# A change to a kernel

A Trainium2 kernel in raw Bass. Each change is traced through the code before it is run; then its result is given, and at the end why.

## The inputs

From the reference program:

~~~python
kernel_name = 'mk_seq_preln_d4_jaxref_r8_a78c78'
~~~

The reference program's inputs, by name, type and shape:

~~~text
L0_attn_x: float32 [16, 256, 128]
L0_attn_Wq: float32 [128, 1024]
L0_attn_Wk: float32 [128, 1024]
L0_attn_Wv: float32 [128, 1024]
L0_attn_Wg: float32 [128, 1024]
L0_attn_Wo: float32 [1024, 128]
L0_attn_w1: float32 [128, 342]
L0_attn_w2: float32 [128, 342]
L0_attn_w3: float32 [342, 128]
L0_attn_g_attn: float32 [128]
L0_attn_g_ffn: float32 [128]
L0_ffn_weight: float32 [128, 128]
L0_ffn_bias: float32 [128]
L1_attn_Wq: float32 [128, 128]
L1_attn_bq: float32 [128]
L1_attn_Wk: float32 [128, 128]
L1_attn_bk: float32 [128]
L1_attn_Wv: float32 [128, 128]
L1_attn_bv: float32 [128]
L1_attn_Wo: float32 [128, 128]
L1_attn_bo: float32 [128]
L1_ffn_wg: float32 [128, 8]
L1_ffn_w1: float32 [8, 128, 512]
L1_ffn_b1: float32 [8, 512]
L1_ffn_w2: float32 [8, 512, 128]
L1_ffn_b2: float32 [8, 128]
L2_attn_Wq: float32 [128, 128]
L2_attn_Wk: float32 [128, 128]
L2_attn_Wv: float32 [128, 128]
L2_attn_Wo: float32 [128, 128]
L2_ffn_ln1_g: float32 [128]
L2_ffn_ln1_b: float32 [128]
L2_ffn_w1: float32 [512, 128]
L2_ffn_b1: float32 [512]
L2_ffn_ln2_g: float32 [512]
L2_ffn_ln2_b: float32 [512]
L2_ffn_w2: float32 [128, 512]
L2_ffn_b2: float32 [128]
L3_attn_ln_gamma: float32 [128]
L3_attn_ln_beta: float32 [128]
L3_attn_W_in: float32 [128, 512]
L3_attn_b_in: float32 [512]
L3_attn_conv_w: float32 [4, 256]
L3_attn_conv_b: float32 [256]
L3_attn_W_x: float32 [256, 96]
L3_attn_W_dt: float32 [64, 256]
L3_attn_b_dt: float32 [256]
L3_attn_A_log: float32 [256, 16]
L3_attn_D: float32 [256]
L3_attn_W_out: float32 [256, 128]
L3_attn_b_out: float32 [128]
L3_ffn_router_w: float32 [128, 8]
L3_ffn_router_b: float32 [8]
L3_ffn_w1: float32 [8, 128, 512]
L3_ffn_b1: float32 [8, 512]
L3_ffn_w2: float32 [8, 512, 128]
L3_ffn_b2: float32 [8, 128]
L3_ffn_ln_g: float32 [128]
L3_ffn_ln_b: float32 [128]
~~~

## The kernel

This version passes the check below. Parts that the changes do not touch are left out, as marked.

~~~python
from contextlib import ExitStack
import concourse.bass as bass
import numpy as np
from concourse import mybir
F32 = mybir.dt.float32
BF16 = mybir.dt.bfloat16
I32 = mybir.dt.int32
U32 = mybir.dt.uint32
ALU = mybir.AluOpType
ACT = mybir.ActivationFunctionType
AXX = mybir.AxisListType.X
ds = bass.ds
P = 128
SEQ = 256
NSEQ = 16
NTILE = NSEQ * SEQ // P
# ... lines 17 to 52 left out
def constants():
# ... lines 54 to 82 left out
    rope = np.zeros((HD, RH, SEQ), np.float32)
# ... lines 84 to 96 left out
EARLY = 8
def load(nc, g):
# ... lines 99 to 101 left out
    sig = Signals(nc, "load")
    sb = Space(nc, "load")
    st = sb("st", [P, EARLY, 6])
# ... lines 105 to 108 left out
    with nc.Block() as block:
# ... lines 110 to 129 left out
        def _(dve):
            dve.wait_ge(g.x_loaded[0], 16)
            for t in range(EARLY):
                dve.bn_stats(st[:, t, :], g.x[:, t * P:(t + 1) * P]).then_inc(stats, 1)
            dve.wait_ge(stats, EARLY)
            for t in range(EARLY):
                dve.bn_aggr(g.mv[:, 2 * t:2 * t + 2], st[:, t, :]).then_inc(aggr, 1)
    sb.close()
    sig.close()
class Norm:
    def __init__(self, g, sb, sig, eps2=None):
# ... lines 141 to 146 left out
    def vector(self, dve):
        g = self.g
        var = g.mv[:, :].rearrange("p (t k) -> p t k", k=2)[:, :, 1]
# ... lines 150 to 169 left out
def mean_of(g, tile):
    return g.mv[:, ds(tile * 2, 1)]
def scale_of(col, tile):
    return col[:, ds(tile, 1)]
class Finish:
    def __init__(self, g, sb, sig, n=2):
        self.g = g
        self.st = [sb(f"fin_st{u}", [P, 2, 6]) for u in range(n)]
        self.mv = [sb(f"fin_mv{u}", [P, 4]) for u in range(n)]
        self.st_ready, self.mv_ready = sig("fin_st", n), sig("fin_mv", n)
    def vector(self, dve, u, i, s, x_ready):
        g = self.g
        wait_apart(dve, g, x_ready, i + 1)
        for h in range(2):
            ins = dve.bn_stats(self.st[u][:, h, :], g.x[:, ds(s * (2 * P) + h * P, P)])
        ins.then_inc(self.st_ready[u], 1)
        wait_apart(dve, g, self.st_ready[u], i + 1)
        for h in range(2):
            ins = dve.bn_aggr(self.mv[u][:, 2 * h:2 * h + 2], self.st[u][:, h, :])
        ins.then_inc(self.mv_ready[u], 1)
        dve.wait_ge(self.mv_ready[u], i + 1)
        dve.tensor_copy(g.mv[:, ds(s * 4, 4)], self.mv[u][:, :])
def gla(nc, g):
    sb, sig = Space(nc, "gla"), Signals(nc, "gla")
# ... lines 194 to 196 left out
    R = range(2)
# ... lines 198 to 215 left out
    st = mid[1][:, 0:NTILE * 6].rearrange("p (t k) -> p t k", k=6)
# ... lines 217 to 342 left out
    var = g.mv[:, :].rearrange("p (t k) -> p t k", k=2)[:, :, 1]
    def dve_statistics(dve, n):
# ... lines 345 to 347 left out
        for t in tiles:
            dve.bn_stats(st[:, t, :], g.x[:, t * P:(t + 1) * P]).then_inc(stats, 1)
        dve.wait_ge(stats, 4 * n + 4)
        for t in tiles:
            dve.bn_aggr(g.mv[:, 2 * t:2 * t + 2], st[:, t, :]).then_inc(aggr, 1)
# ... lines 353 to 617 left out
def swiglu(nc, g):
    sb, sig = Space(nc, "ffn"), Signals(nc, "ffn")
    U = range(2)
    st = [sb(f"st{u}", [P, 2, 6]) for u in U]
    mv = [sb(f"mv{u}", [P, 2, 2]) for u in U]
# ... lines 623 to 632 left out
    names = ["st", "mv", "m2", "ms", "rr", "hn", "hTp", "hT", "ap", "bp", "si", "m", "op", "z", "x", "fst", "fmv"]
    (st_ready, mv_ready, m2_ready, ms_ready, rr_ready, hn_ready, hT_psum, hT_ready, a_psum, b_psum, silu_ready, m_ready,
# ... lines 635 to 642 left out
    def dve_token_stats(dve, s, u):
        for h in range(2):
            ins = dve.bn_stats(st[u][:, h, :], y_of(s, h))
        ins.then_inc(st_ready, 1)
    def dve_token_moments(dve, s, u):
        wait_apart(dve, g, st_ready, s + 1)
        for h in range(2):
            ins = dve.bn_aggr(mv[u][:, h, :], st[u][:, h, :])
        ins.then_inc(mv_ready, 1)
    def dve_token_square(dve, s, u):
        if not known(s) or s > 1:
            dve.wait_ge(rr_ready, s - 1)
        dve.wait_ge(mv_ready, s + 1)
        dve.tensor_tensor(ms[u][:, :], mv[u][:, :, 0], mv[u][:, :, 0], ALU.mult).then_inc(m2_ready, 1)
    def dve_token_power(dve, s, u):
        dve.wait_ge(m2_ready, s + 1)
        dve.scalar_tensor_tensor(out=ms[u][:, :], in0=ms[u][:, :], scalar=1e-6, in1=mv[u][:, :, 1],
# ... lines 660 to 682 left out
    def dve_finish(dve, s, u):
# ... lines 684 to 688 left out
        dve.tensor_copy(g.mv[:, ds(s * 4, 4)], fmv[u][:, :])
# ... lines 690 to 884 left out
def mx_linear(nc, g):
    sb, sig = Space(nc, "mx"), Signals(nc, "mx")
    U = range(2)
# ... lines 888 to 904 left out
    with nc.Block() as block:
        @block.vector
        def _(dve):
            moments = g.mv[:, :].rearrange("p (t k) -> p t k", k=2)
# ... lines 909 to 1003 left out
def causal_attention(nc, g):
    sb, sig = Space(nc, "ca"), Signals(nc, "ca")
    U = range(2)
# ... lines 1007 to 1148 left out
    def dve_keep(dve, s, u):
        dve.wait_ge(fmv_ready, s + 1)
        dve.tensor_copy(g.mv[:, ds(s * 4, 4)], fmv[u][:, :])
# ... lines 1152 to 1202 left out
    with nc.Block() as block:
        @block.vector
        def _(dve):
            moments = g.mv[:, :].rearrange("p (t k) -> p t k", k=2)
# ... lines 1207 to 1263 left out
GT = 4
# ... lines 1265 to 1272 left out
def router(nc, g, name, w, bias, by_weight, cap, queue):
    sb, sig = Space(nc, name), Signals(nc, name)
    U = range(2)
# ... lines 1276 to 1329 left out
    with nc.Block() as block:
        @block.vector
        def _(dve):
            moments = g.mv[:, :].rearrange("p (t k) -> p t k", k=2)
# ... lines 1334 to 1449 left out
            for b in range(STEPS):
# ... lines 1451 to 1465 left out
                with nc.allow_low_precision(reason="up to three times a power of two is exact"):
# ... lines 1467 to 1659 left out
def experts(nc, g, name, w1, b1, w2, b2, last, cap, queue, results):
    sb, sig = Space(nc, name), Signals(nc, name)
# ... lines 1662 to 1673 left out
    st, mv = [sb(f"st{b}", [P, GT, 6]) for b in B3], [sb(f"mv{b}", [P, GT, 2]) for b in B3]
# ... lines 1675 to 1681 left out
    names = ["part", "joint", "sum", "st", "mv", "ve", "rs", "nmr", "n", "scaled", "x", "xb"]
    (part_ready, joint_ready, sum_ready, st_ready, mv_ready, ve_ready, rs_ready, nmr_ready, n_ready, scaled_ready,
# ... lines 1684 to 1687 left out
    with nc.Block() as block:
# ... lines 1689 to 1840 left out
        def _(dve):
# ... lines 1842 to 1875 left out
            def moments(i):
                dve.wait_ge(sum_ready, i + 1)
                if i >= 3:
                    dve.wait_ge(mv_ready, i - 2)
                for t in range(GT):
                    ins = dve.bn_stats(st[i % 3][:, t, :], acc[i % 3][:, t, :] if last else g.x[:, column(i, t)])
                ins.then_inc(st_ready, 1)
            def gathered(i):
                dve.wait_ge(st_ready, i + 1)
                if last and i >= 3:
                    dve.wait_ge(nmr_ready, i - 2)
                for t in range(GT):
                    at = 2 * (i * GT + t)
                    ins = dve.bn_aggr(mv[i % 3][:, t, :] if last else g.mv[:, at:at + 2], st[i % 3][:, t, :])
                ins.then_inc(mv_ready, 1)
            def variance(i):
                dve.wait_ge(mv_ready, i + 1)
                if i >= 3:
                    dve.wait_ge(rs_ready, i - 2)
                dve.tensor_scalar(ve[i % 3][:, :], mv[i % 3][:, :, 1], LN_EPS, None, ALU.add).then_inc(ve_ready, 1)
            def shifts(i):
# ... lines 1897 to 1899 left out
                dve.scalar_tensor_tensor(out=nmr[i % 3][:, :], in0=mv[i % 3][:, :, 0], scalar=-1.0, in1=rs[i % 3][:, :],
# ... lines 1901 to 1921 left out
def experts1(nc, g):
    experts(nc, g, "e1", g.e1_w1, g.e1_b1, g.e1_w2, g.e1_b2, False, CAP1, g.queue1, g.results1)
# ... lines 1924 to 1927 left out
RH, HD = 16, 8
RP = RH // 2
# ... lines 1930 to 1944 left out
def rope_attention(nc, g):
    sb, sig = Space(nc, "ra"), Signals(nc, "ra")
# ... lines 1947 to 1950 left out
    R = range(3)
# ... lines 1952 to 1957 left out
    v = [sb(f"v{k}", [P, 2, RH, 32]) for k in R]
# ... lines 1959 to 1963 left out
    rinv = sb("rinv", [P, 2, RH])
# ... lines 1965 to 2001 left out
    def pe_maxima(pe, n, k, p, a):
        if p == 0 and a == 0:
            pe.wait_ge(copied, n * 64 + 64)
        if p or not first(n):
            pe.wait_ge(mx_ready, n * RH + (2 * p + a - 1))
# ... lines 2007 to 2019 left out
    def pe_scores(pe, s, k, p, a):
        if p == 0 and a == 0:
            pe.wait_ge(neg_ready, s + 1)
        if p or not first(s):
            pe.wait_ge(p_ready, s * RH + (2 * p + a - 1))
# ... lines 2025 to 2031 left out
    def pe_context(pe, s, k, m):
        pe.wait_ge(p_ready, s * RH + (4 * m + 4))
# ... lines 2034 to 2134 left out
    def dve_maxima(dve, n, p):
        for a in range(2):
            dve.wait_ge(m_psum, n * RH + (2 * p + a + 1))
            dve.tensor_reduce(mx[:, :, a, p], halves(MX[a]), AXX, ALU.max).then_inc(mx_ready, 1)
    def dve_offsets(dve, n):
        dve.wait_ge(mx_ready, n * RH + RH)
# ... lines 2141 to 2151 left out
    def dve_divided(dve, s):
        dve.wait_ge(ct_psum, s + 1)
        views = [PR[t][:, :].rearrange("p (h d) -> p h d", h=RH) for t in range(2)]
# ... lines 2155 to 2158 left out
        for t in range(2):
            ins = dve.tensor_tensor(cn[:, t, :].rearrange("p (h d) -> p h d", h=RH), views[t][:, :, 0:HD],
                                    rinv[:, t, :].unsqueeze(2).broadcast_to([P, RH, HD]), ALU.mult)
# ... lines 2162 to 2202 left out
    def act_values(act, n, k):
# ... lines 2204 to 2206 left out
        act.activation(v[k][:, :, :, 0:HD], PR[0][:, 256:512].rearrange("p (a h d) -> p a h d", a=2, h=RH),
# ... lines 2208 to 2211 left out
    def act_exp(act, s, p):
        for a in range(2):
            act.wait_ge(s_psum, s * RH + (2 * p + a + 1))
# ... lines 2215 to 2258 left out
    with nc.Block() as block:
        @block.sync
        def _(sp):
            def spread(n, k):
# ... lines 2263 to 2270 left out
                if n >= 3:
                    sp.wait_ge(s_psum, (n - 2) * RH)
# ... lines 2273 to 2283 left out
        def _(dve):
            moments = g.mv[:, :].rearrange("p (t k) -> p t k", k=2)
# ... lines 2286 to 2314 left out
def ternary_mlp(nc, g):
    sb, sig = Space(nc, "tm"), Signals(nc, "tm")
    U = range(2)
# ... lines 2318 to 2337 left out
    (var_ready, rs_ready, sum2_ready, rs2_ready, rs12_ready, scales_ready, part_ready, sum_psum, unit_ready, wq_ready,
     w_ready, fold_psum, fold_ready, xn_ready, xT_psum, xT_ready, h_psum, a_ready, sq_ready, half_ready, a2_ready, w2_psum,
# ... lines 2340 to 2347 left out
    def dve_norm_inner(dve, part):
        tiles = tiles_of[part]
        mean, var = [g.mv[:, :].rearrange("p (t k) -> p t k", k=2)[:, tiles, j] for j in range(2)]
# ... lines 2351 to 2356 left out
    def dve_norm_outer(dve, part):
        tiles = tiles_of[part]
        mean = g.mv[:, :].rearrange("p (t k) -> p t k", k=2)[:, tiles, 0]
# ... lines 2360 to 2384 left out
    def dve_folded(dve):
# ... lines 2386 to 2389 left out
        dve.memset(w2g[:, :, P:W2], 1.0).then_inc(w_ready, 1)
    def pe_folds(pe):
        pe.wait_ge(w_ready, 1)
# ... lines 2393 to 2501 left out
    def dve_keep(dve, s, u):
# ... lines 2503 to 2507 left out
        dve.tensor_copy(g.mv[:, ds(s * 4, 4)], fmv[u][:, :])
# ... lines 2509 to 2536 left out
    with nc.Block() as block:
        @block.vector
        def _(dve):
            var = g.mv[:, :].rearrange("p (t k) -> p t k", k=2)[:, :, 1]
# ... lines 2541 to 2579 left out
        @block.scalar
        def _(act):
            act.wait_ge(scales_ready, 1)
            act_normalised(act, 0, 0)
            act_tokens(act, 0, 0)
            act_normalised(act, 1, 1)
            act.wait_ge(fold_ready, 1)
            act_hidden(act, 0, 0)
            act_tokens(act, 1, 1)
            act_squares(act, 0, 0)
            act.wait_ge(scales_ready, 2)
            act_normalised(act, 2, 0)
            for s in range(2):
                act_step(act, s, s)
            with act.Fori(1, NSEQ // 2 - 2) as i:
                for u in U:
                    act_step(act, i * 2 + u, u)
            for s in range(NSEQ - 4, NSEQ):
                act_step(act, s, s % 2, s + 1 <= last, s + 2 <= last, s + 3 <= last)
        @block.tensor
        def _(pe):
            pe.wait_ge(part_ready, 1)
            pe.matmul(g.pb[7][:, 0:2], g.ones[:, :], part[:, :], start=True, stop=True).then_inc(sum_psum, 1)
            pe_tokens(pe, 0, 0)
            pe_folds(pe)
            pe_hidden(pe, 0, 0)
            pe_tokens(pe, 1, 1)
            for s in range(2):
                pe_step(pe, s, s)
            with pe.Fori(1, NSEQ // 2 - 1) as i:
                for u in U:
                    pe_step(pe, i * 2 + u, u)
            for s in range(NSEQ - 2, NSEQ):
                pe_step(pe, s, s % 2, s + 1 <= last, s + 2 <= last)
    sb.close()
    sig.close()
DI, NS, DR = 256, 16, 64
ND = DI // P
def mamba(nc, g):
    sb, sig = Space(nc, "mb"), Signals(nc, "mb")
    st, mv = sb("st", [P, 2, 6]), sb("mv", [P, 4])
    R = range(2)
    RH = 4
    RD = 8
    t1, t2 = sb("t1", [P, NTILE]), sb("t2", [P, NTILE])
    rs1, mrs, mrs12 = sb("rs1", [P, NTILE]), sb("mrs", [P, NTILE]), sb("mrs12", [P, NTILE])
    win = sb("win", [P, 2 * DI])
    win4 = sb("win4", [P, 4, DI])
    bin_ = sb("bin", [P, 4])
    cum, edge, conv_all = sb("cum", [P, ND, 4]), sb("edge", [P, ND, 4]), sb("conv_all", [P, ND])
    half_b = sb("half_b", [P, 4])
    A = sb("A", [P, ND, NS])
    xn = sb("xn", [P, 2, P])
    xT = sb("xT", [P, SEQ + 3])
    cv = sb("cv", [P, ND, SEQ])
    rs = sb("rs", [P, ND, SEQ])
    e1, e2 = sb("e1", [P, ND, SEQ]), sb("e2", [P, ND, SEQ])
    uc = [sb(f"uc{k}", [P, ND, SEQ]) for k in R]
    gr = [sb(f"gr{k}", [P, ND, SEQ]) for k in R]
    xd = sb("xd", [P, SEQ])
    top, mid = sb("top", [P, SEQ], BF16), sb("mid", [P, SEQ], BF16)
    bc = [sb(f"bc{k}", [P, SEQ], BF16) for k in R]
    sel = sb("sel", [P, NS], BF16)
    rest = sb("rest", [P, SEQ])
    W_dx = sb("W_dx", [P, ND, P])
    W_dt = sb("W_dt", [P, DI])
    z, az = sb("z", [P, ND, SEQ]), sb("az", [P, ND, SEQ])
    delta = [sb(f"delta{k}", [P, ND, SEQ]) for k in R]
    duT = [sb(f"duT{k}", [P, 2, DI]) for k in R]
    bT = [sb(f"bT{k}", [P, 2, NS]) for k in R]
    w = [sb(f"w{k}", [P, 2, DI]) for k in range(RH)]
    dA = [sb(f"dA{k}", [P, ND, SEQ]) for k in range(RD)]
    hs = [sb(f"hs{k}", [P, 2, ND, SEQ]) for k in R]
    hc = [sb(f"hc{k}", [P, 2, ND, SEQ]) for k in R]
    yy = g.xT[:, 2 * DI:4 * DI].rearrange("p (c t) -> p c t", c=ND)
    yT = g.xT[:, 0:2 * DI].rearrange("p (h d) -> p h d", h=2)
    prep, a_ready, bin_psum = sig("prep"), sig("aready"), sig("binp")
    win_ready, taps_ready, cum_ready, bin_ready = sig("win"), sig("taps"), sig("cum"), sig("bin")
    conv_ready = sig("conv")
    sum_ready, rs_ready, sum2_ready, rs2_ready = sig("nsum"), sig("nrs"), sig("nsum2"), sig("nrs2")
# ... lines 2660 to 2671 stand in the diff
        return isinstance(s, int) and s == 0
    def stats(part):
        tiles = slice(0, 2) if part == 0 else slice(2, NTILE)
        return tiles, g.mv[:, :].rearrange("p (t k) -> p t k", k=2)[:, tiles, :]
    def dve_norm(dve, part):
        tiles, both = stats(part)
        mean, var = both[:, :, 0], both[:, :, 1]
        dve.wait_ge(rs_ready, part + 1)
        dve.tensor_tensor(t2[:, tiles], var, g.rs[:, tiles], ALU.mult).then_inc(sum2_ready, 1)
        dve.wait_ge(sum2_ready, 3 * part + 1)
        dve.tensor_tensor(t2[:, tiles], t2[:, tiles], g.rs[:, tiles], ALU.mult).then_inc(sum2_ready, 1)
        dve.wait_ge(sum2_ready, 3 * part + 2)
        dve.tensor_scalar(t2[:, tiles], t2[:, tiles], 1e-5, None, ALU.add).then_inc(sum2_ready, 1)
        dve.scalar_tensor_tensor(out=mrs[:, tiles], in0=mean, scalar=-1.0, in1=g.rs[:, tiles], op0=ALU.mult,
                                 op1=ALU.mult)
        dve.tensor_scalar(rs1[:, tiles], g.rs[:, tiles], 1.0, None, ALU.add)
        dve.wait_ge(rs2_ready, part + 1)
        dve.tensor_tensor(g.rs12[:, tiles], g.rs2[:, tiles], g.rs[:, tiles], ALU.mult).then_inc(rs12_ready, 1)
        dve.wait_ge(rs12_ready, part + 1)
        dve.scalar_tensor_tensor(out=mrs12[:, tiles], in0=mean, scalar=-1.0, in1=g.rs12[:, tiles], op0=ALU.mult,
                                 op1=ALU.mult).then_inc(scales_ready, 1)
    def pool_rs(pool, part):
        tiles, _ = stats(part)
        pool.tensor_tensor(g.rs[:, tiles], t1[:, tiles], g.neg_half[:, tiles], ALU.pow).then_inc(rs_ready, 1)
    def pool_rs2(pool, part):
        tiles, _ = stats(part)
        pool.wait_ge(sum2_ready, 3 * part + 3)
# ... lines 2699 to 2707 stand in the diff
                                     op0=ALU.mult, op1=ALU.add).then_inc(rest_ready, 1)
        if stage == 7:
            dve.wait_ge(mid_ready, s + 1)
            dve.scalar_tensor_tensor(out=bc[k][:, :], in0=mid[:, :], scalar=g.part_signs[:, 1:2], in1=rest[:, :],
                                     op0=ALU.mult, op1=ALU.add).then_inc(bc_ready, 1)
        if stage == 6:
# ... lines 2714 to 2721 stand in the diff
        for h in range(2):
            ins = act.activation(xn[:, h, :], g.x[:, ds(s * (2 * P) + h * P, P)], ACT.Identity,
                                 bias=scale_of(mrs12, s * 2 + h), scale=scale_of(g.rs12, s * 2 + h))
        ins.then_inc(xn_ready, 1)
    def act_residual(act, s):
        for h in range(2):
            x = g.x[:, ds(s * (2 * P) + h * P, P)]
            ins = act.activation(x, x, ACT.Identity, bias=scale_of(mrs, s * 2 + h), scale=scale_of(rs1, s * 2 + h))
        ins.then_inc(x0_ready, 1)
    def act_prepare(act, s, k, stage):
        if stage == 0:
            act.wait_ge(xT_psum, s + 1)
            act.activation(xT[:, 3:3 + SEQ], TB[:, 0:256], ACT.Copy).then_inc(xT_ready, 1)
        if stage == 1:
            act.wait_ge(ur_psum, s + 1)
            for c in range(ND):
                ins = act.activation(cv[:, c, :], UB[:, c * 256:(c + 1) * 256], ACT.Identity, bias=half_b[:, c:c + 1],
                                     scale=0.5)
            ins.then_inc(ub_ready, 1)
        if stage == 2:
            act.wait_ge(ub_ready, s + 1)
            act.activation(e1[:, :, :], cv[:, :, :], ACT.Tanh).then_inc(rc_ready, 1)
        if stage == 9:
            act.wait_ge(r_psum, s + 1)
            if not first(s):
                act.wait_ge(gr_ready, s)
            for c in range(ND):
                ins = act.activation(rs[:, c, :], RB[:, c * 256:(c + 1) * 256], ACT.Identity,
                                     bias=half_b[:, 2 + c:3 + c], scale=0.5)
            ins.then_inc(r_ready, 1)
            act.wait_ge(r_ready, s + 1)
            act.activation(e2[:, :, :], rs[:, :, :], ACT.Tanh).then_inc(er_ready, 1)
        if stage == 4:
            act.wait_ge(xd_psum, s + 1)
            act.activation(xd[:, :], TB[:, 256:512], ACT.Copy)
            act.activation(top[:, :], TB[:, 256:512], ACT.Copy).then_inc(xd_ready, 1)
        if stage == 5:
            act.wait_ge(rest_ready, s + 1)
            act.activation(mid[:, :], rest[:, :], ACT.Copy).then_inc(mid_ready, 1)
            act.wait_ge(d_psum, s + 1)
            for c in range(ND):
                ins = act.activation(z[:, c, :], UB[:, c * 256:(c + 1) * 256], ACT.Identity, bias=g.b_dt[:, c:c + 1])
            ins.then_inc(z_ready, 1)
        if stage == 6:
            act.wait_ge(z_ready, s + 1)
            act.activation(az[:, :, :], z[:, :, :], ACT.Abs).then_inc(az_ready, 1)
            act.wait_ge(az_ready, s + 1)
            act.activation(az[:, :, :], az[:, :, :], ACT.Exp, scale=-1.0).then_inc(ez_ready, 1)
            act.wait_ge(bT_psum, s + 1)
            act.activation(bT[k][:, :, :], halves(TB[:, 0:256])[:, :, P - NS:P], ACT.Copy).then_inc(bT_ready, 1)
            act.wait_ge(ez_ready, s + 1)
            act.activation(az[:, :, :], az[:, :, :], ACT.Ln, bias=1.0).then_inc(lz_ready, 1)
        if stage == 8:
            act.wait_ge(duT_psum, s + 1)
            act.activation(duT[k][:, :, :], TB[:, :].rearrange("p (h d) -> p h d", h=2), ACT.Copy)\
                .then_inc(duT_ready, 1)
    def pe_prepare(pe, s, k, stage):
        if stage == 0:
            pe.wait_ge(xn_ready, s + 1)
            if not first(s):
                pe.wait_ge(duT_ready, s)
            for h in range(2):
                ins = pe.transpose(TB[:, h * P:(h + 1) * P], xn[:, h, :], g.ident[:, :])
            ins.then_inc(xT_psum, 1)
        if stage == 1:
            pe.wait_ge(xT_ready, s + 1)
            if not first(s):
                pe.wait_ge(z_ready, s)
        if stage in (1, 2):
            c = stage - 1
            for tap in range(4):
                pe.matmul(UB[:, c * 256:(c + 1) * 256], win4[:, tap, c * P:(c + 1) * P], xT[:, tap:tap + SEQ],
                          start=(tap == 0), stop=False)
            ins = pe.matmul(UB[:, c * 256:c * 256 + 3], g.ident[:, :], edge[:, c, 0:3], start=False, stop=True)
            if c == ND - 1:
                ins.then_inc(ur_psum, 1)
        if stage == 9:
            for c in range(ND):
                ins = pe.matmul(RB[:, c * 256:(c + 1) * 256], win[:, DI + c * P:DI + (c + 1) * P], xT[:, 3:3 + SEQ],
                                start=True, stop=True)
            ins.then_inc(r_psum, 1)
        if stage == 4:
            pe.wait_ge(uc_ready, s + 1)
            for c in range(ND):
                ins = pe.matmul(TB[:, 256:512], W_dx[:, c, :], uc[k][:, c, :], start=(c == 0), stop=(c == ND - 1))
            ins.then_inc(xd_psum, 1)
        if stage == 5:
            pe.wait_ge(xd_ready, s + 1)
            for c in range(ND):
                ins = pe.matmul(UB[:, c * 256:(c + 1) * 256], W_dt[:, c * P:(c + 1) * P], xd[:, :],
                                start=True, stop=True)
            ins.then_inc(d_psum, 1)
        if stage == 7:
            pe.wait_ge(rest_ready, s + 1)
            for h in range(2):
                ins = pe.transpose(TB[:, h * P:(h + 1) * P], xd[:, h * P:(h + 1) * P], g.ident[:, :])
            ins.then_inc(bT_psum, 1)
        if stage == 6:
            pe.wait_ge(du_ready, s + 1)
            pe.wait_ge(bT_ready, s + 1)
            for h in range(2):
                for c in range(ND):
                    ins = pe.transpose(TB[:, h * DI + c * P:h * DI + (c + 1) * P], z[:, c, h * P:(h + 1) * P],
                                       g.ident[:, :])
            ins.then_inc(duT_psum, 1)
    def dve_scan(dve, s, n):
        dve.wait_ge(dA_ready, s * NS + (n + 1))
        dve.wait_ge(dbu_psum, s * NS + (n + 1))
        if n >= RH or not first(s):
            dve.wait_ge(hc_ready, s * (NS // 2) + (n // 2 - 1))
        dve.tensor_tensor_scan(hs[n // 2 % 2][:, n % 2, :, :].rearrange("p c t -> p (c t)"),
                               dA[n % RD][:, :, :].rearrange("p c t -> p (c t)"), DB[n % 2][:, :], 0.0,
                               ALU.mult, ALU.add).then_inc(hs_ready, 1)
    def dve_read(dve, s, grp):
        dve.wait_ge(hs_ready, s * NS + (2 * grp + 2))
        dve.wait_ge(bc_psum, s * (NS // 2) + (grp + 1))
        if grp >= 2 or not first(s):
            dve.wait_ge(y_psum, s * (NS // 2) + (grp - 1))
        dve.tensor_tensor(hc[grp % 2][:, :, :, :], hs[grp % 2][:, :, :, :],
                          RC[grp % 2][:, :].rearrange("p (n t) -> p n t", n=2).unsqueeze(2)
                          .broadcast_to([P, 2, ND, SEQ]), ALU.mult).then_inc(hc_ready, 1)
    def dve_finish(dve, s, k):
        dve.wait_ge(yb_psum, s + 1)
        if not first(s):
            dve.wait_ge(o_psum, s)
        for c in range(ND):
            ins = dve.scalar_tensor_tensor(out=yy[:, c, :], in0=uc[k][:, c, :], scalar=g.m_D[:, c:c + 1],
                                           in1=RB[:, c * 256:(c + 1) * 256], op0=ALU.mult, op1=ALU.add)
        ins.then_inc(yy_ready, 1)
    def dve_residual(dve, s):
        dve.wait_ge(o_psum, s + 1)
        dve.wait_ge(x0_ready, s + 1)
        dve.tensor_tensor(g.x[:, seq_cols(s)], RB[:, 0:256], g.x[:, seq_cols(s)], ALU.add).then_inc(x_ready, 1)
    def dve_stats(dve, s):
        wait_apart(dve, g, x_ready, s + 1)
        for h in range(2):
            ins = dve.bn_stats(st[:, h, :], g.x[:, ds(s * (2 * P) + h * P, P)])
        ins.then_inc(st_ready, 1)
    def dve_mean(dve, s):
        wait_apart(dve, g, st_ready, s + 1)
        for h in range(2):
            ins = dve.bn_aggr(mv[:, 2 * h:2 * h + 2], st[:, h, :])
        ins.then_inc(mv_ready, 1)
    def dve_keep(dve, s):
        dve.wait_ge(mv_ready, s + 1)
        dve.tensor_copy(g.mv[:, ds(s * 4, 4)], mv[:, :]).then_inc(mvs_ready, 1)
    def act_decay(act, s, k, n):
        if n >= RD or not first(s):
            act.wait_ge(hs_ready, s * NS + (n - RD + 1))
        if n == 0:
            act.wait_ge(dl_ready, s + 1)
        for c in range(ND):
# ... lines 2874 to 2881 stand in the diff
        if s or n >= RH:
            pool.wait_ge(dbu_psum, s * NS + n - RH + 1)
        for h in range(2):
            ins = pool.tensor_scalar(w[n % RH][:, h, :], duT[k][:, h, :], bT[k][:, h, n:n + 1], None, ALU.mult)
        ins.then_inc(w_ready, 1)
    def act_inputs(act, s, k, n):
        act.wait_ge(duT_ready, s + 1)
        if n >= RH or not first(s):
            act.wait_ge(dbu_psum, s * NS + (n - RH + 1))
# ... lines 2891 to 2896 stand in the diff
            pool.wait_ge(yg_ready, s - 1)
        pool.tensor_tensor(gr[k][:, :, :], e2[:, :, :], rs[:, :, :], ALU.mult).then_inc(gp_ready, 1)
        pool.wait_ge(gp_ready, s + 1)
        pool.tensor_tensor(gr[k][:, :, :], gr[k][:, :, :], rs[:, :, :], ALU.add).then_inc(gr_ready, 1)
    def pool_finish(pool, s, k):
        pool.wait_ge(yy_ready, s + 1)
        pool.wait_ge(gr_ready, s + 1)
# ... lines 2904 to 2912 stand in the diff
            for h in range(2):
                ins = pe.transpose(DB[n % 2][:, c * 256 + h * P:c * 256 + (h + 1) * P],
                                   w[n % RH][:, h, c * P:(c + 1) * P], g.ident[:, :])
        ins.then_inc(dbu_psum, 1)
    def pe_broadcast(pe, s, k, grp):
        if grp == 0:
            pe.wait_ge(bc_ready, s + 1)
        for j in range(2):
            col = 2 * grp + j
            ins = pe.matmul(RC[grp % 2][:, j * 256:(j + 1) * 256], sel[:, col:col + 1].broadcast_to([P, P]),
                            bc[k][:, :], start=True, stop=True)
        ins.then_inc(bc_psum, 1)
    def pe_sum(pe, s, grp):
        pe.wait_ge(hc_ready, s * (NS // 2) + (grp + 1))
        if grp == 0 and not first(s):
            pe.wait_ge(yT_ready, s)
        for j in range(2):
            n = 2 * grp + j
            for h in range(2):
                for c in range(ND):
                    at = h * DI + c * P
                    ins = pe.matmul(YB[:, at:at + P], hc[grp % 2][:, j, c, h * P:(h + 1) * P], g.ident[:, :],
                                    start=(n == 0 and at == 0), stop=(n == NS - 1 and at == 3 * P), is_transpose=True)
        ins.then_inc(y_psum, 1)
    def pe_channels(pe, s):
        pe.wait_ge(yT_ready, s + 1)
        if not (isinstance(s, int) and s == NSEQ - 1):
            pe.wait_ge(r_ready, s + 2)
        for c in range(ND):
            for h in range(2):
                ins = pe.transpose(RB[:, c * SEQ + h * P:c * SEQ + (h + 1) * P], yT[:, h, c * P:(c + 1) * P], g.ident[:, :])
        ins.then_inc(yb_psum, 1)
    def act_result(act, s):
        act.wait_ge(y_psum, s * (NS // 2) + NS // 2)
        if not first(s):
            act.wait_ge(yb_psum, s)
        act.activation(yT[:, :, :], YB[:, :].rearrange("p (h d) -> p h d", h=2), ACT.Copy).then_inc(yT_ready, 1)
    def pe_out(pe, s, k):
        pe.wait_ge(yg_ready, s + 1)
        for h in range(2):
            o = RB[:, h * P:(h + 1) * P]
            for c in range(ND):
                pe.matmul(o, yy[:, c, h * P:(h + 1) * P], g.W_out[:, c, :], start=(c == 0), stop=False)
# ... lines 2956 to 2965 stand in the diff
            body(eng, 0, 0, 1)
            with eng.Fori(0, NSEQ // 2 - 1) as i:
                body(eng, i * 2 + 1, 1, i * 2 + 2)
                body(eng, i * 2 + 2, 0, i * 2 + 3)
            body(eng, NSEQ - 1, 1, None)
            end(eng)
        return run
    def dve_start(dve):
        for stage in (4, 5, 7, 6):
            dve_prepare(dve, 0, 0, stage)
        dve_norm(dve, 1)
    def dve_body(dve, s, k, nxt):
        for n in range(NS):
            dve_scan(dve, s, n)
            if n == FINISH and not first(s):
                dve_finish(dve, s - 1, 1 - k)
            if n % 2 == 0 and n:
                dve_read(dve, s, n // 2 - 1)
            elif n == 0 and not first(s):
                dve_read(dve, s - 1, NS // 2 - 1)
            if not first(s):
                if n == RESIDUAL:
                    dve_residual(dve, s - 1)
                if n == RESIDUAL + 1:
                    dve_stats(dve, s - 1)
                if n == RESIDUAL + 2:
                    dve_mean(dve, s - 1)
                if n == RESIDUAL + 3:
                    dve_keep(dve, s - 1)
            if nxt is not None and n in DVE_WHEN:
                for stage in DVE_WHEN[n]:
                    dve_prepare(dve, nxt, 1 - k, stage)
    def dve_end(dve):
        dve_read(dve, NSEQ - 1, NS // 2 - 1)
        dve_finish(dve, NSEQ - 1, 1)
        dve_residual(dve, NSEQ - 1)
        dve_stats(dve, NSEQ - 1)
        dve_mean(dve, NSEQ - 1)
        dve_keep(dve, NSEQ - 1)
    def act_start(act):
        act.wait_ge(scales_ready, 1)
        act_tokens(act, 0)
        for stage in (0, 1, 2, 4, 5, 6, 8, 9):
# ... lines 3009 to 3015 stand in the diff
            if n == 0 and nxt is not None:
                act_tokens(act, nxt)
            if n + AHEAD < NS:
                act_decay(act, s, k, n + AHEAD)
            elif nxt is not None:
                act_decay(act, nxt, 1 - k, n + AHEAD - NS)
            if n == IN_PLACE and not first(s):
                act_residual(act, s - 1)
            if n == 1 and not first(s):
                act_result(act, s - 1)
            if by_act(n) and n + RH < NS:
                act_inputs(act, s, k, n + RH)
            elif by_act(n) and nxt is not None:
                act_inputs(act, nxt, 1 - k, n + RH - NS)
            if nxt is not None and n in ACT_WHEN:
                for stage in ACT_WHEN[n]:
                    act_prepare(act, nxt, 1 - k, stage)
    def act_end(act):
        act_result(act, NSEQ - 1)
        act_residual(act, NSEQ - 1)
    def pe_start(pe):
        for stage in (0, 1, 2, 4, 5, 7, 9, 6):
            pe_prepare(pe, 0, 0, stage)
        for grp in range(2):
            pe_broadcast(pe, 0, 0, grp)
        for n in range(2):
            pe_inputs(pe, 0, n)
    def pe_body(pe, s, k, nxt):
        for n in range(NS):
            if n + 2 < NS:
                pe_inputs(pe, s, n + 2)
            elif nxt is not None:
                pe_inputs(pe, nxt, n + 2 - NS)
            if n == 0 and not first(s):
                pe_sum(pe, s - 1, NS // 2 - 1)
                pe_broadcast(pe, s, k, 1)
            if n % 2 == 0 and n:
                pe_sum(pe, s, n // 2 - 1)
                if n // 2 + 1 < NS // 2:
                    pe_broadcast(pe, s, k, n // 2 + 1)
                elif nxt is not None:
                    pe_broadcast(pe, nxt, 1 - k, 0)
            if n == BACK and not first(s):
                pe_channels(pe, s - 1)
            if n == OUT and not first(s):
                pe_out(pe, s - 1, 1 - k)
            if nxt is not None and n in PE_WHEN:
                for stage in PE_WHEN[n]:
                    if stage == 9 and not first(s):
                        pe.wait_ge(x_ready, s)
                    pe_prepare(pe, nxt, 1 - k, stage)
    def pe_end(pe):
        pe_sum(pe, NSEQ - 1, NS // 2 - 1)
        pe_channels(pe, NSEQ - 1)
        pe_out(pe, NSEQ - 1, 1)
    def nothing(eng):
        pass
    with nc.Block() as block:
        @block.gpsimd
        def _(pool):
            pool.wait_ge(sum_ready, 1)
            pool_rs(pool, 0)
            pool_rs2(pool, 0)
            pool.wait_ge(win_ready, 1)
            for tap in range(4):
                ins = pool.tensor_tensor(win4[:, tap, :], win[:, 0:DI], g.conv_rows[:, tap * DI:(tap + 1) * DI],
                                         ALU.mult)
# ... lines 3083 to 3088 stand in the diff
                        pool_inputs(pool, s, s % 2, n)
                    if n == POOL_GATE:
# ... lines 3091 to 3096 stand in the diff
            var = g.mv[:, :].rearrange("p (t k) -> p t k", k=2)[:, :, 1]
            dve.tensor_scalar(t1[:, :], var, LN_EPS, None, ALU.add).then_inc(sum_ready, 1)
            dve.tensor_scalar(win[:, :], g.W_in[:, :], g.m_gamma[:, 0:1], None, ALU.mult).then_inc(win_ready, 1)
            dve_norm(dve, 0)
            dve.memset(xT[:, 0:3], 0.0)
            dve.wait_ge(bin_psum, 1)
            dve.tensor_tensor(bin_[:, :], g.pb[7][:, 0:4], g.b_in[:, :], ALU.add).then_inc(bin_ready, 1)
            cw = g.conv_w
            dve.tensor_copy(cum[:, :, 2:3], cw[:, :, 0:1]).then_inc(cum_ready, 1)
            for tap, col in ((1, 1), (2, 0), (3, 3)):
                before = {1: 2, 0: 1, 3: 0}[col]
                dve.wait_ge(cum_ready, tap)
                dve.tensor_tensor(cum[:, :, col:col + 1], cum[:, :, before:before + 1], cw[:, :, tap:tap + 1],
                                  ALU.add).then_inc(cum_ready, 1)
            dve.wait_ge(cum_ready, 4)
            dve.wait_ge(bin_ready, 1)
            for c in range(ND):
                dve.tensor_scalar(edge[:, c, :], cum[:, c, :], bin_[:, c:c + 1], -1.0, ALU.mult, ALU.mult)
                ins = dve.scalar_tensor_tensor(out=conv_all[:, c:c + 1], in0=cum[:, c, 3:4], scalar=bin_[:, c:c + 1],
                                               in1=g.conv_b[:, c:c + 1], op0=ALU.mult, op1=ALU.add)
            ins.then_inc(conv_ready, 1)
            dve.wait_ge(conv_ready, 1)
            dve.tensor_scalar(half_b[:, 0:ND], conv_all[:, :], 0.5, None, ALU.mult)
            dve.tensor_scalar(half_b[:, 2:4], bin_[:, 2:4], 0.5, None, ALU.mult).then_inc(prep, 1)
            dve.wait_ge(a_ready, 1)
            dve.tensor_scalar(A[:, :, :], A[:, :, :], -1.0, None, ALU.mult)
            for copy in range(3):
                at = DR + copy * NS
                dve.tensor_copy(W_dx[:, :, at:at + NS], g.W_x[:, :, DR + NS:DR + 2 * NS])
            dve.tensor_copy(W_dx[:, :, P - NS:P], g.W_x[:, :, DR:DR + NS])
            dve.tensor_copy(W_dx[:, :, 0:DR], g.W_x[:, :, 0:DR])
            dve.memset(W_dt[DR:P, :], 0.0)
            dve.tensor_copy(W_dt[0:DR, :], g.W_dt[:, :])
            dve.tensor_copy(sel[:, :], g.part_sum[:, :])
            for k in range(RD):
                ins = dve.memset(dA[k][:, :, 0:1], 0.0)
            ins.then_inc(prep, 1)
            turns(dve_start, dve_body, dve_end)(dve)
        @block.scalar
        def _(act):
            act.activation(A[:, :, :], g.A_log[:, :, :], ACT.Exp).then_inc(a_ready, 1)
            act.wait_ge(prep, 2)
            turns(act_start, act_body, act_end)(act)
        @block.tensor
        def _(pe):
            for c in range(4):
                ins = pe.matmul(g.pb[7][:, c:c + 1], g.W_in[:, c * P:(c + 1) * P], g.m_beta[:, 0:1], start=True,
                                stop=True)
            ins.then_inc(bin_psum, 1)
            pe.wait_ge(prep, 2)
            pe.wait_ge(taps_ready, 1)
            turns(pe_start, pe_body, pe_end)(pe)
    sb.close()
    sig.close()
class Globals:
    pass
LAYERS = [load, gla, swiglu, mx_linear, causal_attention, router1, experts1,
          rope_attention, ternary_mlp, mamba, router3, experts3]
def program(nc, ins, consts, out):
    g = Globals()
    ctx = ExitStack()
    with ctx:
        def sb(name, shape, dt=F32):
            return ctx.enter_context(nc.sbuf_tensor(name, shape, dt))
        g.banks = ctx.enter_context(nc.psum_tensor("bank", [P, 8, 512], F32))
        g.pb = [g.banks[:, b, :] for b in range(8)]
        g.rope_rows = nc.dram_tensor("rope_rows", (3, 2, PRODS, P, SEQ), BF16, kind="Internal").ap()
        g.out = out
        g.x = sb("x", [P, NTILE * P])
        g.mv = sb("mv", [P, NTILE * 2])
        g.rs, g.rs2, g.rs12 = sb("rs", [P, NTILE]), sb("rs2", [P, NTILE]), sb("rs12", [P, NTILE])
        g.ident, g.neg_half, g.ones = sb("ident", [P, P]), sb("neg_half", [P, NTILE]), sb("ones", [P, P])
        g.scrap, g.waits, g.pool = sb("scrap", [P, 64]), 0, nc.gpsimd
        g.zeros, g.xT, g.gate = sb("zeros", [P, NTILE]), sb("rows_or_y", [P, NTILE * ROW]), sb("gate", [P, 2, NTILE])
        def dram(name, rows, cols):
            return nc.dram_tensor(name, (rows, cols), F32, kind="Internal").ap()
        g.queue1, g.rows3 = dram("queue1", E_N * CAP1 + RESULTS, ROW), dram("rows3", TOKENS, P)
        g.source, g.target = sb("source", [P, SLOTS], U32), sb("target", [P, SLOTS], U32)
        g.results1, g.results3 = dram("results1", RESULTS + E_N * CAP1, P), dram("results3", RESULTS + E_N * CAP3, P)
        g.y = g.xT
# ... lines 3177 to 3224 left out
        g.e1_w1, g.e1_b1, g.e1_w2, g.e1_b2 = expert_weights("e1", *(ins["L1_ffn_" + n] for n in ("w1", "b1", "w2", "b2")))
# ... lines 3226 to 3296 left out
~~~

## The check

Each version is built for the chip and then run in the instruction-level simulator with its race detector on. The run must end, and the outputs must be finite and agree with the reference within bounds. A version can fail by a data race, a semaphore race, a deadlock, NaN or inf, wrong values, a read of memory that it has not written, or a refusal by the build. The simulator fills memory that was never written with NaN and refuses most reads of bytes that still belong to an earlier tile.

## Change 1, to the kernel above

~~~diff
--- before.py
+++ after.py
@@ -2660,12 +2660,12 @@
     rs12_ready, scales_ready = sig("nrs12"), sig("nscales")
     names = ["xn", "xTp", "xT", "urp", "ub", "rc", "rp", "r", "er", "gr", "uc", "xdp", "xd", "dp", "rest", "mid", "bTp", "bT", "bc", "z", "az",
              "ez", "lz", "dl", "du", "duTp", "duT", "dA", "w", "dbu", "cp", "hs", "hc", "y", "yy", "op", "x0", "x",
-             "st", "mv", "mvs", "yT", "yb", "wa", "yg", "gp"]
+             "st", "mv", "mvs", "yT", "yb", "wa", "yg", "gp", "up"]
     (xn_ready, xT_psum, xT_ready, ur_psum, ub_ready, rc_ready, r_psum, r_ready, er_ready,
      gr_ready, uc_ready, xd_psum, xd_ready, d_psum,
      rest_ready, mid_ready, bT_psum, bT_ready, bc_ready, z_ready, az_ready, ez_ready, lz_ready, dl_ready, du_ready, duT_psum, duT_ready,
      dA_ready, w_ready, dbu_psum, bc_psum, hs_ready, hc_ready, y_psum, yy_ready, o_psum, x0_ready, x_ready,
-     st_ready, mv_ready, mvs_ready, yT_ready, yb_psum, wa_ready, yg_ready, gp_ready) = [sig(n) for n in names]
+     st_ready, mv_ready, mvs_ready, yT_ready, yb_psum, wa_ready, yg_ready, gp_ready, up_ready) = [sig(n) for n in names]
     DB, RC, YB = g.pb[0:2], g.pb[2:4], g.pb[4]
     TB, UB, RB = g.pb[5], g.pb[6], g.pb[7]
     def first(s):
@@ -2699,9 +2699,7 @@
         pool.tensor_tensor(g.rs2[:, tiles], t2[:, tiles], g.neg_half[:, tiles], ALU.pow).then_inc(rs2_ready, 1)
     def dve_prepare(dve, s, k, stage):
         if stage == 4:
-            dve.wait_ge(rc_ready, s + 1)
-            dve.scalar_tensor_tensor(out=uc[k][:, :, :], in0=e1[:, :, :], scalar=1.0, in1=cv[:, :, :],
-                                     op0=ALU.add, op1=ALU.mult).then_inc(uc_ready, 1)
+            return
         if stage == 5:
             dve.wait_ge(xd_ready, s + 1)
             dve.scalar_tensor_tensor(out=rest[:, :], in0=top[:, :], scalar=g.part_signs[:, 0:1], in1=TB[:, 256:512],
@@ -2714,8 +2712,6 @@
             dve.wait_ge(lz_ready, s + 1)
             dve.scalar_tensor_tensor(out=delta[k][:, :, :], in0=z[:, :, :], scalar=0.0, in1=az[:, :, :],
                                      op0=ALU.max, op1=ALU.add).then_inc(dl_ready, 1)
-            dve.wait_ge(dl_ready, s + 1)
-            dve.tensor_tensor(z[:, :, :], delta[k][:, :, :], uc[k][:, :, :], ALU.mult).then_inc(du_ready, 1)
     def act_tokens(act, s):
         if not first(s):
             act.wait_ge(xT_psum, s)
@@ -2874,8 +2870,8 @@
             ins = act.activation(dA[n % RD][:, c, 1:SEQ], delta[k][:, c, 1:SEQ], ACT.Exp, scale=A[:, c, n:n + 1])
         ins.then_inc(dA_ready, 1)
     def by_act(n):
-        return n % RH == RH - 1
-    PER_POOL, PER_ACT = NS - NS // RH, NS // RH
+        return n % 2 == 1
+    PER_ENGINE = NS // 2
     def pool_inputs(pool, s, k, n):
         if n == 0:
             pool.wait_ge(duT_ready, s + 1)
@@ -2891,6 +2887,16 @@
         for h in range(2):
             ins = act.activation(w[n % RH][:, h, :], duT[k][:, h, :], ACT.Copy, scale=bT[k][:, h, n:n + 1])
         ins.then_inc(wa_ready, 1)
+    def pool_convolved(pool, s, k):
+        pool.wait_ge(rc_ready, s + 1)
+        if s >= 2:
+            pool.wait_ge(yy_ready, s - 1)
+        pool.tensor_tensor(uc[k][:, :, :], e1[:, :, :], cv[:, :, :], ALU.mult).then_inc(up_ready, 1)
+        pool.wait_ge(up_ready, s + 1)
+        pool.tensor_tensor(uc[k][:, :, :], uc[k][:, :, :], cv[:, :, :], ALU.add).then_inc(uc_ready, 1)
+    def pool_scaled(pool, s, k):
+        pool.wait_ge(dl_ready, s + 1)
+        pool.tensor_tensor(z[:, :, :], delta[k][:, :, :], uc[k][:, :, :], ALU.mult).then_inc(du_ready, 1)
     def pool_gate(pool, s, k):
         pool.wait_ge(er_ready, s + 1)
         if s >= 2:
@@ -2904,9 +2910,9 @@
         pool.tensor_tensor(yy[:, :, :], yy[:, :, :], gr[k][:, :, :], ALU.mult).then_inc(yg_ready, 1)
     def pe_inputs(pe, s, n):
         if by_act(n):
-            pe.wait_ge(wa_ready, s * PER_ACT + (n // RH + 1))
+            pe.wait_ge(wa_ready, s * PER_ENGINE + (n // 2 + 1))
         else:
-            pe.wait_ge(w_ready, s * PER_POOL + (n - n // RH + 1))
+            pe.wait_ge(w_ready, s * PER_ENGINE + (n // 2 + 1))
         if n >= 2 or not first(s):
             pe.wait_ge(hs_ready, s * NS + (n - 1))
         for c in range(ND):
@@ -2956,10 +2962,11 @@
             ins = pe.matmul(o, g.ones[0:1, :], g.b_out[:, :], start=False, stop=True)
         ins.then_inc(o_psum, 1)
     AHEAD = 4
-    DVE_WHEN = {6: (4,), 8: (5,), 9: (7,), 10: (6,)}
-    ACT_WHEN = {1: (0,), 3: (1, 2), 7: (4,), 8: (5,), 9: (6,), 11: (8, 9)}
-    PE_WHEN = {0: (0,), 1: (1,), 2: (2,), 6: (4,), 7: (5,), 8: (7,), 10: (9,), 11: (6,)}
-    IN_PLACE, BACK, FINISH, POOL_GATE, POOL_FINISH, OUT, RESIDUAL = 0, 2, 4, 4, 7, 7, 9
+    DVE_WHEN = {6: (4,), 8: (5,), 9: (7,), 11: (6,)}
+    ACT_WHEN = {1: (0,), 3: (1, 2), 7: (4,), 8: (5,), 9: (6,), 11: (9,), 12: (8,)}
+    PE_WHEN = {0: (0,), 1: (1,), 2: (2,), 6: (4,), 7: (5,), 8: (7,), 10: (9,), 12: (6,)}
+    IN_PLACE, BACK, FINISH, POOL_GATE, POOL_FINISH, POOL_CONVOLVED, POOL_SCALED, OUT, RESIDUAL =\
+        0, 2, 4, 4, 7, 8, 14, 7, 9
     def turns(start, body, end):
         def run(eng):
             start(eng)
@@ -3009,7 +3016,8 @@
             act_prepare(act, 0, 0, stage)
         for n in range(AHEAD):
             act_decay(act, 0, 0, n)
-        act_inputs(act, 0, 0, RH - 1)
+        act_inputs(act, 0, 0, 1)
+        act_inputs(act, 0, 0, 3)
         act.wait_ge(scales_ready, 2)
     def act_body(act, s, k, nxt):
         for n in range(NS):
@@ -3083,6 +3091,8 @@
             ins.then_inc(taps_ready, 1)
             pool_rs(pool, 1)
             pool_rs2(pool, 1)
+            pool_convolved(pool, 0, 0)
+            pool_scaled(pool, 0, 0)
             for s in range(NSEQ):
                 for n in range(NS):
                     if not by_act(n):
@@ -3091,6 +3101,10 @@
                         pool_gate(pool, s, s % 2)
                     if n == POOL_FINISH and s:
                         pool_finish(pool, s - 1, 1 - s % 2)
+                    if n == POOL_CONVOLVED and s + 1 < NSEQ:
+                        pool_convolved(pool, s + 1, 1 - s % 2)
+                    if n == POOL_SCALED and s + 1 < NSEQ:
+                        pool_scaled(pool, s + 1, 1 - s % 2)
             pool_finish(pool, NSEQ - 1, 1)
         @block.vector
         def _(dve):
~~~

### Trace

1. The hunks, in order.
   - Names: one new semaphore, `up_ready`.
   - `dve_prepare`: stage 4 becomes `return`, losing the wait on `rc_ready` and the write of `uc[k]`. Stage 6 loses the `z` product with its wait on `dl_ready` and its `du_ready` increment.
   - `by_act` becomes odd n, and `PER_ENGINE = 8`.
   - New `pool_convolved` (`e1`, `cv`, `uc`, `up_ready`, `uc_ready`) and `pool_scaled` (`delta`, `uc`, `z`, `du_ready`).
   - `pe_inputs`: new thresholds on `wa_ready` and `w_ready`.
   - Placement: DVE stage 6 goes to n=11, ACT stage 8 and PE stage 6 to n=12, and two new Pool positions appear, 8 and 14.
   - `act_start`: inputs 1 and 3 instead of 3 alone.
   - Pool stream: two calls before the loop, two inside it.

2. Arithmetic and legality. Is `e1*cv + cv` the old value? The old form was `(e1 + 1) * cv`, so it is the same up to rounding. All operands are F32 SBUF tiles of shape [P, ND, SEQ]. The Trainium skill bars GpSimd from PSUM, and neither new function names a bank. The second Pool op reads `uc[k]` after `pool.wait_ge(up_ready, s + 1)`, and its increments are 1 per s.

3. Counts of `w`. ACT produces n=1,3,...,15, eight per sequence, and n=3 gives `s*8 + 2`, its second increment. Pool produces 0,2,...,14, and n=14 gives `s*8 + 8`. The slots are n % 4, so ACT owns 1 and 3 and Pool owns 0 and 2. Reuse is held by `dbu_psum`: for s=0, n=5, ACT waits for 0+5-4+1 = 2, which is input 1 transposed. At s=1, n=1 it waits for 16-4+2 = 14, which is input 13. The slots are safe.

4. WAR on `uc[k]`. `pool_convolved` for s=2 overwrites `uc[0]`. Its late reader is `dve_finish(0)`, whose increment makes `yy_ready` 1, and the wait is `yy_ready >= s - 1 = 1`. The PE read of sequence 0 precedes `xd_ready`, far upstream of that. Ordered.

5. WAR on `e1`, `cv`, `z`.
   - ACT rewrites `cv` only after its stage 4 waited on `xd_psum`, which follows PE's `pe.wait_ge(uc_ready, s + 1)`. `uc_ready` comes from Pool's last read of `cv`, and `up_ready` was met after the read of `e1`.
   - `z` is overwritten by Pool after `dl_ready`, which follows DVE's read and, through `lz_ready`, ACT's Abs read. PE transposes it after `du_ready`.
   - ACT rewrites `z` for the next sequence only after `d_psum`, which is later in PE order than those transposes.

6. Steady state, middle trip s=5: can it stall?
   - Pool at n=8 does input 8, then `pool_convolved(6)`, which needs `rc_ready` 7 (ACT n=3) and `yy_ready` 5 (DVE n=4).
   - PE at n=6 does `pe_inputs(5, 8)`, needing w 8*5+5 = 45, which Pool supplies before the convolution. It then waits for `uc_ready` 7.
   - `pool_finish(4)` at Pool n=7 needs `yy_ready` 5, which depends on `pe_channels` at PE n=2. Nothing there comes from after PE n=6.
   - Pool at n=14 needs `dbu_psum` 80+11 = 91, made at PE n=8. Then `dl_ready` 7 comes from DVE n=11.
   - PE n=12 then gets `du_ready` 7, and ACT n=12 gets `duT_psum` 7, before `act_inputs(6, 1)` at n=13.
   - No cycle appears in the middle trips. In the last trip, s=15, both new calls are skipped by `s + 1 < NSEQ`, and DVE and PE have `nxt` None there.

7. The start-up needs its own run, because it is outside the loop. Pool's stream is: `sum_ready` 1, `pool_rs(0)`, `pool_rs2(0)`, the taps, `pool_rs(pool, 1)`, `pool_rs2(pool, 1)`, then `pool_convolved(pool, 0, 0)`. Question: can `pool_rs2(pool, 1)` get past its wait before `uc` exists? It says `pool.wait_ge(sum2_ready, 3 * part + 3)`, that is 6.

8. Who raises `sum2_ready` to 6? `dve_norm(dve, 0)` gives three increments in the DVE preamble, reaching 3. The next three are in `dve_norm(dve, 1)`. The printed DVE block calls only part 0 directly, and part 1 is in `dve_start`, after `for stage in (4, 5, 7, 6): dve_prepare(dve, 0, 0, stage)`. The diff does not touch that function.

9. DVE in `dve_start`: stage 4 returns at once. Stage 5 begins with `dve.wait_ge(xd_ready, s + 1)`, that is 1. `xd_ready` is raised only by ACT stage 4, after `act.wait_ge(xd_psum, s + 1)`. `xd_psum` comes from PE stage 4, after `pe.wait_ge(uc_ready, s + 1)`. `uc_ready` is now raised only by `pool_convolved`, since the DVE increment was removed.

10. The ring closes: Pool is held at `sum2_ready >= 6` with the value at 3. DVE is held at `xd_ready >= 1`, ACT at `xd_psum >= 1`, PE at `uc_ready >= 1`. DVE would have to finish stage 5 to reach `dve_norm(dve, 1)`. Before the change DVE made `uc` itself from `rc_ready`, so it passed stage 5 without any Pool work behind the wait in `pool_rs2(pool, 1)`, and Pool could sit waiting for `sum2_ready` harmlessly.

11. Could anything escape it? Each engine's sequencer runs its stream in order, so Pool cannot start the convolution past an unmet wait. ACT and PE reach their waits: `act_tokens(0)` needs `scales_ready` 1, from part 0, and PE stages 0 to 2 need `xn`, `xT` and the taps, all made earlier. No alternative increment of `sum2_ready` or `uc_ready` is printed inside `mamba`, where its streams are shown whole.

12. Weighing. The new buffer accesses and the steady-state thresholds close, and no build rule is seen to be broken. The start-up cycle is certain on every schedule and falls before the first scan: Pool waits for DVE's second norm part, while DVE waits through ACT and PE for Pool's first convolution. The forecast is a deadlock on entering the mamba layer.

Verdict before the run: it deadlocks (chance of passing: 2 in 100).

### Result

The version deadlocked.

~~~text
DeadlockException: Deadlock detected!
simulate(): machine quiescent with 67 timeline(s) still parked — deadlock:
  core 0 I-12220: parked on SemWait { wait: SyncWait { sync_type: semaphore, id: 196, ant_name: Some("mb_nsum2"), wait_mode: sem_ge_imm, wait_value: Some(6), wait_reg: None }, receive_overhead_ns: 35 }
  core 0 I-12909: parked on SemWait { wait: SyncWait { sync_type: semaphore, id: 232, ant_name: Some("mb_xd"), wait_mode: sem_ge_imm, wait_value: Some(1), wait_reg: None }, receive_overhead_ns: 7 }
[cut]
~~~

## Trying a fix

Steps 7 to 10 already found this fault. The parked wait on `mb_nsum2` for 6 is Pool in `pool_rs2(pool, 1)`, and the one on `mb_xd` for 1 fits DVE stage 5. Pool must make sequence 0's `uc` before that wait; calling `pool_convolved(pool, 0, 0)` earlier supplies it.

~~~diff
--- before.py
+++ after.py
@@ -3090,8 +3090,8 @@
                                          ALU.mult)
             ins.then_inc(taps_ready, 1)
+            pool_convolved(pool, 0, 0)
+            pool_scaled(pool, 0, 0)
             pool_rs(pool, 1)
             pool_rs2(pool, 1)
-            pool_convolved(pool, 0, 0)
-            pool_scaled(pool, 0, 0)
             for s in range(NSEQ):
                 for n in range(NS):
~~~

Pool now raises `uc_ready` once `rc_ready` is 1, which needs only part 0 and the taps. DVE then passes stages 5, 7 and 6, and its `dl_ready` frees `pool_scaled`. Only afterwards does `dve_norm(dve, 1)` need `pool_rs(pool, 1)`, so no ring remains. All counts stay the same. The risk is a race or stall in the new steady state that the start-up hid, but the printed thresholds close, so passing is likely. Chance of passing: 88 in 100.

The patched version passed the check.

The run confirms that the start-up ring is gone and that the rest of the change completes in the simulator; the patched version was not run on a chip. The patch cures the fault, but `pool_rs(pool, 1)` need not have moved: it has no wait of its own, and only the wait in `pool_rs2(pool, 1)` stood in the ring. Calling `dve_norm(dve, 1)` before the stages in `dve_start` would also break the ring (not run). In the forecast, "needs only part 0 and the taps" is false: `act.wait_ge(prep, 2)` also stands first.

## Why change 1 failed

The deciding rule is that each engine meets its waits in program order. Before the change DVE made `uc` itself, so Pool's wait in `pool_rs2(pool, 1)`, which stands after the taps, did not hold back stage 5. The Trainium skill's page "Debugging Trainium Hangs" names an unsatisfiable set of semaphore waits as a usual cause of a hang, so a chip would hang too (not run).

The trace in hindsight. The forecast was right, and by the right cause. Steps 7 to 10 decided it, and both printed waits of the message match them. The ACT and PE links come from the code, since the message is cut. The recounted values 14, 45 and 91 and the eight increments per engine hold. Step 6 found no cycle in the middle trips, and the patched version supports this in the simulator, because it keeps those placements and thresholds. The trace named no second fault, and the run of the patched version showed none.

To carry over. When work that signals a semaphore moves to another engine, list the waits already standing before its new place, and check that none of them is met only by an instruction that follows, on any engine, a wait that depends on that same work, directly or through other engines.
